# A change to a kernel

A Trainium2 kernel in raw Bass. Each change is traced through the code before it is run; then its result is given, and at the end why.

## The inputs

The reference program's inputs, by name, type and shape:

~~~text
x: float32 [4, 2048, 512]
ctx_1024: float32 [4, 77, 512]
L0_xattn_Wq: float32 [512, 512]
L0_xattn_Wo: float32 [512, 512]
L0_ffn_clip_x: float32 [1]
L0_ffn_clip_down: float32 [1]
L0_ffn_w_gate: float32 [1408, 512]
L0_ffn_w_up: float32 [1408, 512]
L0_ffn_w_down: float32 [512, 1408]
~~~

## The kernel

This version passes the check below. Parts that the changes do not touch are left out, as marked.

~~~python
from contextlib import ExitStack
import numpy as np
import concourse.bass as bass
from concourse import mybir
P = 128
F32 = mybir.dt.float32
F32R = mybir.dt.float32r
BF16 = mybir.dt.bfloat16
I8 = mybir.dt.int8
ACT = mybir.ActivationFunctionType
ALU = mybir.AluOpType
AX = mybir.AxisListType
RMAX = bass.bass_isa.ReduceOp.max
BATCH, SEQ, D = 4, 2048, 512
KEYS = 77
HEADS = 16
DH = D // HEADS
INNER = 1408
EPS = 1e-5
QMAX = 127.0
KT = D // P
HG = P // DH
GROUPS = D // P
TOK = 512
TT = TOK // P
BLOCKS = BATCH * SEQ // TOK
BPB = SEQ // TOK
TILES = BLOCKS * TT
IT = INNER // P
SM_SCALE = float(DH) ** -0.5
HELD_FROM = 12
STEPS = 4 * BLOCKS
assert GROUPS == 4 and TT == 4 and BPB % 2 == 0 and BLOCKS % 2 == 0
def held(b, p):
    if b is None or b < HELD_FROM:
        return p
    return 2 + b - HELD_FROM if b < BLOCKS - 1 else 0
HELD = [(HELD_FROM - 1, (HELD_FROM - 1) % 2), (BLOCKS - 1, held(BLOCKS - 1, 1))] + [
    (b, held(b, b % 2)) for b in range(HELD_FROM, BLOCKS - 1)]
NH = len(HELD)
ORDER = [b for b, _ in HELD] + list(range(BLOCKS - NH))
BUFFER = [HELD[k % NH][1] for k in range(BLOCKS)]
def after(eng, sem, n, cap=STEPS):
    if isinstance(n, int):
        if n <= 0:
            return
        n = min(n, cap)
    eng.wait_ge(sem, n)
class Chain:
    def __init__(self, eng, sem):
        self.eng, self.sem, self.n, self.base = eng, sem, 0, 0
    def step(self, ins):
        ins.then_inc(self.sem, 1)
        self.n += 1
        self.eng.wait_ge(self.sem, self.base + self.n)
    def enter_loop(self, u, per_turn):
        self.before, self.per = self.base + self.n, per_turn
        self.base, self.n = u * per_turn + self.before, 0
    def leave_loop(self, turns):
        assert self.n == self.per, self.n
        self.base, self.n = self.before + turns * self.per, 0
def xattn_ffn(nc, x, xT_all, ctxT, WqT, WoT, clip_x, clip_down, w_gate, w_up, w_down, ident, headmask, negsel, out):
    dram = lambda n, s, dt: nc.dram_tensor(n, s, dt, kind="Internal").ap()
    x1_d = dram("x1_d", [BLOCKS, P, TT, D], F32)
    h_d = dram("h_d", [BLOCKS, P, IT * TOK], F32)
    gu_d = dram("gu_d", [2 * IT, P, D], BF16)
    dn_d = dram("dn_d", [KT, P, INNER], BF16)
    dsc_d = dram("dsc_d", [KT, P, 1], F32)
    rs_d = dram("rs_d", [BLOCKS, TT, P, 1], F32)
    x_t = x.rearrange("b (n p t) d -> (b n) t p d", t=TT, p=P)
    x_k = xT_all.rearrange("(k p) (b t) -> b k p t", p=P, t=TOK)
    out_t = out.rearrange("b (n p t) d -> (b n) p t d", t=TT, p=P)
    with ExitStack() as top:
        keep = lambda n, s, dt=F32: top.enter_context(nc.sbuf_tensor(n, s, dt))
        sem = lambda n: top.enter_context(nc.semaphore(n))
        id32 = keep("id32", [P, P])
        id16 = keep("id16", [P, P], BF16)
        wscale = keep("wscale", [P, 2 * IT])
        dscale = keep("dscale", [P, D])
        sig = keep("sig", [P, 2])
        mom = keep("mom", [P, BLOCKS, TT, 4])
        x1_out = [sem(f"x1_out{g}") for g in range(TT)]
        x1_in = [sem(f"e_x1_in{p}") for p in range(2)]
        gu_in = [sem(f"e_gu_in{n}") for n in range(len(GU_CHUNKS))]
        dn_in = sem("e_dn_in")
        ds_in = sem("ds_in")
        with ExitStack() as ffn:
            keep2 = lambda n, s, dt=F32: ffn.enter_context(nc.sbuf_tensor(n, s, dt))
            gu = keep2("gu", [P, 2 * IT, KT, P], BF16)
            c8 = keep2("e_c8", [P, 2, TT, D], I8)
            sg = keep2("e_sg", [P, 2, TOK])
            keep2("e_pad", [P, 512])
            x1 = keep2("x1", [P, 2, TT, D])
            dn = keep2("dn", [P, KT, IT, P], BF16)
        with ExitStack() as early:
            keep1 = lambda n, s, dt=F32: early.enter_context(nc.sbuf_tensor(n, s, dt))
            xT = keep1("a_xT", [P, 2, 2, KT, TOK], F32R)
            wq = keep1("wq", [P, 2, KT, D], F32R)
            xs = keep1("a_xs", [P, RINGS, D])
            xt32 = keep1("a_xt32", [P, RINGX, TOK])
            attend(nc, x_t, x_k, ctxT, WqT, WoT, clip_x, clip_down, w_gate, w_up, w_down, ident, headmask, negsel,
                   x1_d, gu_d, dn_d, dsc_d, rs_d, id32, id16, wscale, dscale, sig, mom, xT, wq, xs, xt32,
                   gu, x1, dn, x1_out, x1_in, gu_in, dn_in, ds_in)
        with ExitStack() as ffn:
            keep2 = lambda n, s, dt=F32: ffn.enter_context(nc.sbuf_tensor(n, s, dt))
            keep2("f_early", [P, 4 * KT * TOK + 2 * KT * D + (RINGS + RINGX) * D])
            hmax = keep2("hmax", [P, IT])
            h = keep2("h", [P, 1 + BLOCKS - HELD_FROM, IT, TOK])
            expand(nc, x1_d, h_d, gu, c8, sg, x1, h, hmax, mom, sig, wscale, id32, id16, x1_out, x1_in, gu_in)
            contract(nc, h_d, x1_d, out_t, gu, dn, h, x1, hmax, sig, dscale, id32, dn_in, ds_in)
class Item:
    def __init__(self, n):
        self.n, self.block, self.g = n, n // GROUPS, n % GROUPS
        self.par, self.batch, self.ring = self.block % 2, self.block // BPB, n % RINGQ
RINGQ = 7
RINGS, RINGX = 2, 4
class Step:
    def __init__(self, i):
        self.i, self.raw = i, i % 2
        self.down = i >= 2 * IT
        self.row, c = divmod(i - 2 * IT, 2 * DCH) if self.down else (i, 0)
        self.measured = not self.down or c < DCH
        self.coded = not self.down or c >= DCH
        self.c = c % DCH if self.down else 0
        self.width = min(D, INNER - D * self.c) if self.down else D
        self.last = not self.down or c == DCH - 1
        self.code = i if not self.down else 2 * IT + DCH * self.row + self.c
        self.scale = i if not self.down else 2 * IT + self.row
        self.ring = self.code % 2
DCH = -(-INNER // D)
WSTEPS = 2 * IT + 2 * DCH * KT
WCODES = 2 * IT + DCH * KT
GU_CHUNKS = ((0, 4), (4, 8), (8, IT))
W_FIRST = 4
WARM_LOADS, WARM_MAX, WARM_CODES, WARM_TILE, WARM_TURNED, WARM_END, WARM_DOWN = 8, 9, 9, 1, 3, 9, 8
def attend(nc, x_t, x_k, ctxT, WqT, WoT, clip_x, clip_down, w_gate, w_up, w_down, ident, headmask, negsel,
           x1_d, gu_d, dn_d, dsc_d, rs_d, id32, id16, wscale, dscale, sig, mom, xT, wq, xs, xt32,
           gu, x1, dn, x1_out, x1_in, gu_in, dn_in, ds_in):
    PER = GROUPS * BPB
    NK = BATCH * KEYS
    with ExitStack() as st:
        sb = lambda n, s, dt=F32: st.enter_context(nc.sbuf_tensor(n, s, dt))
        ps = lambda n, s, dt=F32: st.enter_context(nc.psum_tensor(n, s, dt))
        sem = lambda n: st.enter_context(nc.semaphore(n))
        wo = sb("a_wo", [P, 2, KT, D], F32R)
        xr = sb("a_xr", [P, TT, D])
        with ExitStack() as pro:
            wc32 = pro.enter_context(nc.sbuf_tensor("p_wc32", [P, KT, D], F32))
        qT = sb("a_qT", [P, RINGQ, 2, TOK], F32R)
        with ExitStack() as pro:
            tmp = lambda n, s, dt=F32: pro.enter_context(nc.sbuf_tensor(n, s, dt))
# ... lines 152 to 174 left out
        with ExitStack() as pro:
            wo32 = pro.enter_context(nc.sbuf_tensor("p_wo32", [P, KT, D], F32))
# ... lines 177 to 188 left out
        epsb = sb("a_epsb", [P, 1])
        lnv = sb("a_lnv", [P, TT])
        r0 = sb("a_r0", [P, TT])
        rt = sb("a_rt", [P, TT])
        rs = sb("a_rs", [P, TT])
        S = ps("a_S", [P, 4, 512])
        Q = ps("a_Q", [P, 512])
        O = ps("a_O", [P, 512])
        A = ps("a_A", [P, 512])
        DN = ps("a_DN", [P, 512])
# ... lines 199 to 205 left out
        ds_out = sem("w_ds_out")
        cx_in, id_in, mask_in, clip_in, p_hi, p_lo, k_done, k_hi, k_lo, kbd_rdy, v_done, v_rdy, esig_rdy = (sem("p_" + n) for n in (
            "cx_in", "id_in", "mask_in", "clip_in", "hi", "lo", "k_done", "k_hi", "k_lo", "kbd_rdy", "v_done", "v_rdy", "esig_rdy"))
        w_measured, w_scaled, w_coded, w_cast = (sem("w_" + n) for n in ("measured", "scaled", "coded", "cast"))
        (w_in, c_in, cx_lo, wo_hi, wo_lo, consts, mx_zero, statted, r0_rdy, rs_rdy, rs_out, rsb_in, r_turned, rsb_rdy,
         xT_h, xT_l, q_done, q_scaled, qT_h, qT_l, scored, m_scored, maxed, m_turned, mT_rdy, exped,
         summed, valued, ln_done, rcp_rdy, att_rdy, aT_h, aT_l, projected, x1_rdy, mom_rdy, wsum, centred,
# ... lines 213 to 218 left out
        FIRST = -9
        SLOTS = range(FIRST, STEPS + 9)
        def at(k, lag):
            return Item(k + lag) if 0 <= k + lag < STEPS else None
        def projection(n):
            return O[:] if n.block < BLOCKS - 1 else S[:, n.g]
        def weight(i):
            return Step(i) if 0 <= i < WSTEPS else None
        def v_bank(b):
            return (DN, O)[b % 2]
        with nc.Block() as block:
# ... lines 230 to 327 left out
                def spread_k(b, j):
                    nc.gpsimd.tensor_scalar(kbd[:, b % 2, :, j], kt[:, b, 0].bitcast(F32), hmask[:, j:j + 1], None,
                                            ALU.mult).then_inc(kbd_rdy, 1)
# ... lines 331 to 365 left out
            def _(act):
                nc.scalar.preload_act_table_set("natural_log_exp_and_others")
                def split_wq(n):
                    act.wait_ge(wq_in[n], 16)
                    nc.scalar.activation(wr[:, 0, 2 * n:2 * n + 2], wq32[:, 2 * n:2 * n + 2], ACT.Copy).then_inc(p_hi, 1)
# ... lines 371 to 375 left out
                def copy_v(b):
                    act.wait_ge(v_done, b + 1)
                    nc.scalar.activation(v[:, b], v_bank(b)[0:KEYS], ACT.Copy).then_inc(v_rdy, 1)
# ... lines 379 to 382 left out
                for k in SLOTS:
# ... lines 384 to 417 left out
                    if (n := at(k, 4)):
                        after(act, scored, n.n - RINGQ + 1)
                        act.wait_ge(q_scaled, n.n + 1)
                        nc.scalar.activation(qT[:, n.ring, 0], q32[:], ACT.Copy).then_inc(qT_h, 1)
                    if 2 <= k + 5 < BATCH:
                        copy_v(k + 5)
                    if -1 <= k < KT - 1:
                        act.wait_ge(w_in, 16)
                        nc.scalar.activation(wo[:, 0, k + 1], wo32[:, k + 1], ACT.Copy).then_inc(wo_hi, 1)
                    if (w := weight(k - W_FIRST - 1)) and w.coded:
                        act.wait_ge(w_raw_in[w.raw], 16 * (w.i // 2 + 1))
                        act.wait_ge(w_scaled, w.scale + 1)
                        after(act, w_cast, w.code - 1)
                        nc.scalar.activation(wc[:, w.ring, 0:w.width], wraw[:, w.raw, 0:w.width], ACT.Copy,
                                             scale=winv[:, w.scale:w.scale + 1]).then_inc(w_coded, 1)
            @block.vector
            def _(dve):
# ... lines 435 to 451 left out
                for k in SLOTS:
# ... lines 453 to 490 left out
                    if (n := at(k, -8)):
                        t = xr[:, n.g]
                        dve.wait_ge(x1_rdy, n.n + 1)
                        own.step(nc.vector.bn_stats(bst1[:], t))
                        nc.vector.tensor_reduce(mom[:, n.block, n.g, 3:4], t, AX.X, ALU.min)
                        nc.vector.bn_aggr(mom[:, n.block, n.g, 0:2], bst1[:]).then_inc(mom_rdy, 1)
                    if k % 4 == 1 and (n := at(k, -1)):
                        dve.wait_ge(m_turned, n.block + 1)
                        nc.vector.tensor_copy(mT[:], A[:]).then_inc(mT_rdy, 1)
                    if (n := at(k, 4)):
# ... lines 501 to 661 left out
                            mm = nc.tensor.matmul(A[DH * h:DH * (h + 1)], v[:, now.batch, P * now.g + DH * h:P * now.g + DH * (h + 1)],
                                                  pr[:, h], start=True, stop=True)
                        mm.then_inc(valued, 1)
def expand(nc, x1_d, h_d, gu, c8, sg, x1, h, hmax, mom, sig, wscale, id32, id16, x1_out, x1_in, gu_in):
    GU = 3
    with ExitStack() as st:
        sb = lambda n, s, dt=F32: st.enter_context(nc.sbuf_tensor(n, s, dt))
        ps = lambda n, s, dt=F32: st.enter_context(nc.psum_tensor(n, s, dt))
        sem = lambda n: st.enter_context(nc.semaphore(n))
        lnv, r0, rt, rs, lo, hi = (sb("x_" + n, [P, TILES]) for n in ("lnv", "r0", "rt", "rs", "lo", "hi"))
        xmul = sb("x_mul", [P, TILES])
        xadd = sb("x_add", [P, TILES])
        gus = sb("x_gus", [P, 2 * IT])
        tmax, gmax, sx, inv, clip, epsb = (sb("x_" + n, [P, 1]) for n in ("tmax", "gmax", "sx", "inv", "clip", "epsb"))
        cb = sb("e_cb", [P, 2, TT, D], BF16)
        cT = sb("e_cT", [P, 2, KT, TOK], BF16)
        hm = sb("e_hm", [P, 2, IT])
        G = ps("e_G", [P, GU, TOK])
        U = ps("e_U", [P, GU, TOK])
        T = ps("e_T", [P, 2, 2 * TOK], BF16)
        s_eps, s_r0, s_tmax, s_gmax, s_own, s_aown, s_scale = (sem("x_" + n) for n in (
            "eps", "r0", "tmax", "gmax", "own", "aown", "scale"))
        h_out = [sem(f"e_h_out{p}") for p in range(2)]
        cT_rdy = [sem(f"e_cT_rdy{p}") for p in range(2)]
        coded, cast, first_cast, first_turned, first_even, first_odd, gated, upped, silued, h_rdy, h_maxed, s_acc = (sem("e_" + n) for n in (
            "coded", "cast", "first_cast", "first_turned", "first_even", "first_odd", "gated", "upped", "silued", "h_rdy", "h_maxed", "acc"))
        CHUNKS = GU_CHUNKS
        m4 = mom[:].rearrange("p b t m -> p (b t) m")
        mean, var, top, low = (m4[:, :, k] for k in range(4))
        def bank_before(t):
            return GU if t >= GU else (IT - max(s for s in range(IT) if s % GU == t % GU)) + t
        def run(engine, blk):
            for b in range(BLOCKS):
                blk(b // 2, b % 2)
        def number(u, p):
            return 2 * u + p if isinstance(u, int) else None
        def more(u, p):
            return number(u, p) != BLOCKS - 1
        def place(u, p):
            return held(number(u, p), p)
        with nc.Block() as block:
            @block.sync
            def _(sp):
                def turn(u, p):
                    b = 2 * u + p
                    sp.wait_ge(cast, b)
                    after(sp, upped, (b - 1) * IT, 1 << 30)
                    for t in range(TT):
                        sp.dma_start_transpose(cT[:, p, :, P * t:P * (t + 1)], cb[:, p, t]).then_inc(cT_rdy[p], 16)
                def blk(u, p):
                    b = 2 * u + p
                    if number(u, p) is None or number(u, p) < BLOCKS - 2:
                        sp.wait_ge(coded, (b + 1) * TT)
                        for g in range(TT):
                            sp.wait_ge(x1_out[g], 16 * (b + 3))
                        sp.dma_start(x1[:, p], x1_d[b + 2]).then_inc(x1_in[p], 16)
                    for a, z in CHUNKS:
                        if number(u, p) is None or number(u, p) < HELD_FROM:
                            sp.wait_ge(h_rdy, b * IT + z)
                            sp.dma_start(h_d[b, :, TOK * a:TOK * z], h[:, p, a:z].rearrange("p t n -> p (t n)")).then_inc(h_out[p], 16)
                        if a == 0 and more(u, p):
                            turn(u + p, 1 - p)
                run(sp, blk)
                for p in range(2):
                    sp.wait_ge(coded, (BLOCKS - 1 + p) * TT)
                    sp.dma_start(x1[:, p], x1_d[ORDER[p]]).then_inc(x1_in[p], 16)
                for p in range(2):
                    sp.wait_ge(x1_in[p], 16 * (BLOCKS // 2 + 1))
                for p in range(2):
                    sp.wait_ge(h_out[p], 16 * len(CHUNKS) * HELD_FROM // 2)
            @block.scalar
            def _(act):
                def code(u, p, t):
                    b = 2 * u + p
                    if t == 0:
                        act.wait_ge(x1_in[p], 16 * (u + 1))
                        if b == 1:
                            act.wait_ge(s_scale, 2)
                        if b == 2:
                            act.wait_ge(first_turned, TT)
                        after(act, cT_rdy[p], 16 * TT * (u - 1 + p), 1 << 30)
                    nc.scalar.activation(c8[:, p, t], x1[:, p, t], ACT.Identity, bias=xadd[:, bass.ds(b * TT + t, 1)],
                                         scale=xmul[:, bass.ds(b * TT + t, 1)]).then_inc(coded, 1)
                    if t == TT - 1 and b > 0:
                        act.wait_ge(coded, (b + 1) * TT)
                        nc.scalar.activation(cb[:, p], c8[:, p], ACT.Copy).then_inc(cast, 1)
                def blk(u, p):
                    b = 2 * u + p
                    for t in range(IT):
                        act.wait_ge(gated, b * IT + t + 1)
                        s = (p * IT + t) % 2
                        after(act, h_rdy, b * IT + t - 1, 1 << 30)
                        if b + t == 0:
                            act.wait_ge(s_acc, 1)
                        nc.scalar.activation(sg[:, s], G[:, t % GU], ACT.Silu, scale=gus[:, t:t + 1]).then_inc(silued, 1)
                        if more(u, p) and 1 <= t <= TT:
                            code(u + p, 1 - p, t - 1)
                act.wait_ge(s_eps, 1)
                nc.scalar.activation(lnv[:], var, ACT.Ln, bias=epsb[:, 0:1]).then_inc(s_aown, 1)
                act.wait_ge(s_aown, 1)
                nc.scalar.activation(r0[:], lnv[:], ACT.Exp, scale=-0.5).then_inc(s_r0, 1)
                nc.scalar.preload_act_table_set("silu_and_others")
                act.wait_ge(s_scale, 1)
                for t in range(TT):
                    code(0, 0, t)
                act.wait_ge(first_turned, TT)
                for k in (1, 3):
                    nc.scalar.activation(cT[:, 0, k], T[:, k % 2, TOK * (k // 2):TOK * (k // 2 + 1)], ACT.Copy).then_inc(first_odd, 1)
                run(act, blk)
            @block.vector
            def _(dve):
                own = Chain(dve, s_own)
                nc.vector.memset(epsb[:], EPS).then_inc(s_eps, 1)
                own.step(nc.vector.tensor_tensor(hi[:], top, mean, ALU.subtract))
                own.step(nc.vector.tensor_tensor(lo[:], mean, low, ALU.subtract))
                own.step(nc.vector.tensor_tensor(hi[:], hi[:], lo[:], ALU.max))
                own.step(nc.vector.reciprocal(clip[:], sig[:, 0:1]))
                dve.wait_ge(s_r0, 1)
                own.step(nc.vector.scalar_tensor_tensor(out=rt[:], in0=var, scalar=EPS, in1=r0[:], op0=ALU.add, op1=ALU.mult))
                own.step(nc.vector.scalar_tensor_tensor(out=rt[:], in0=rt[:], scalar=-0.5, in1=r0[:], op0=ALU.mult, op1=ALU.mult))
                own.step(nc.vector.scalar_tensor_tensor(out=rs[:], in0=rt[:], scalar=1.5, in1=r0[:], op0=ALU.add, op1=ALU.mult))
                own.step(nc.vector.tensor_tensor(hi[:], hi[:], rs[:], ALU.mult))
                nc.vector.tensor_reduce(tmax[:], hi[:], AX.X, ALU.max).then_inc(s_tmax, 1)
                own.step(nc.vector.tensor_scalar(rs[:], rs[:], clip[:, 0:1], QMAX, ALU.mult, ALU.mult))
                dve.wait_ge(s_gmax, 1)
                own.step(nc.vector.tensor_reduce(gmax[:], U[:, GU - 1, 0:P], AX.X, ALU.max))
                own.step(nc.vector.reciprocal(inv[:], gmax[:]))
                for a, z in ((0, TT), (TT, TILES)):
                    own.step(nc.vector.tensor_scalar(xmul[:, a:z], rs[:, a:z], inv[:, 0:1], None, ALU.mult))
                    nc.vector.scalar_tensor_tensor(out=xadd[:, a:z], in0=mean[:, a:z], scalar=-1.0, in1=xmul[:, a:z],
                                                   op0=ALU.mult, op1=ALU.mult).then_inc(s_scale, 1)
                own.step(nc.vector.tensor_scalar(sx[:], gmax[:], sig[:, 0:1], 1.0 / QMAX, ALU.mult, ALU.mult))
                own.step(nc.vector.tensor_scalar(gus[:], wscale[:], sx[:, 0:1], None, ALU.mult))
                nc.vector.memset(hmax[:], 0.0).then_inc(s_acc, 1)
                def blk(u, p):
                    b = 2 * u + p
                    for t in range(IT):
                        dve.wait_ge(silued, b * IT + t + 1)
                        dve.wait_ge(upped, b * IT + t + 1)
                        if t == 0 and number(u, p) not in range(HELD_FROM, BLOCKS - 1):
                            stored = HELD_FROM // 2 if number(u, p) == BLOCKS - 1 else u
                            after(dve, h_out[place(u, p)], 16 * len(CHUNKS) * stored, 1 << 30)
                        s = (p * IT + t) % 2
                        nc.vector.scalar_tensor_tensor(out=h[:, place(u, p), t], in0=U[:, t % GU], scalar=gus[:, IT + t:IT + t + 1],
                                                       in1=sg[:, s], op0=ALU.mult, op1=ALU.mult).then_inc(h_rdy, 1)
                        if t > 0:
                            dve.wait_ge(h_rdy, b * IT + t)
                            nc.vector.tensor_reduce(hm[:, p, t - 1:t], h[:, place(u, p), t - 1], AX.X, ALU.max, apply_absolute_value=True)
                    dve.wait_ge(h_rdy, b * IT + IT)
                    nc.vector.tensor_reduce(hm[:, p, IT - 1:IT], h[:, place(u, p), IT - 1], AX.X, ALU.max,
                                            apply_absolute_value=True).then_inc(h_maxed, 1)
                    dve.wait_ge(h_maxed, b + 1)
                    dve.wait_ge(s_acc, b + 1)
                    nc.vector.tensor_tensor(hmax[:], hmax[:], hm[:, p], ALU.max).then_inc(s_acc, 1)
                for t in range(TT):
                    dve.wait_ge(coded, t + 1)
                    nc.vector.tensor_copy(cb[:, 0, t], c8[:, 0, t]).then_inc(first_cast, 1)
                dve.wait_ge(first_turned, TT)
                for k in (0, 2):
                    nc.vector.tensor_copy(cT[:, 0, k], T[:, k % 2, TOK * (k // 2):TOK * (k // 2 + 1)]).then_inc(first_even, 1)
                for g in range(TT):
                    dve.wait_ge(x1_out[g], 16 * BLOCKS)
                run(dve, blk)
            @block.tensor
            def _(pe):
                def blk(u, p):
                    b = 2 * u + p
                    after(pe, cT_rdy[p], 16 * TT * (u + p), 1 << 30)
                    for t in range(IT):
                        if number(u, p) == 0:
                            for n, (a, z) in enumerate(CHUNKS):
                                if t == a:
                                    pe.wait_ge(gu_in[n], 32)
                        n = b * IT + t - bank_before(t) + 1
                        after(pe, silued, n, 1 << 30)
                        for k in range(KT):
                            if b + t == 0:
                                pe.wait_ge(first_odd if k % 2 else first_even, k // 2 + 1)
                            mm = nc.tensor.matmul(G[:, t % GU], gu[:, t, k], cT[:, p, k], start=(k == 0), stop=(k == KT - 1))
                        mm.then_inc(gated, 1)
                        after(pe, h_rdy, n, 1 << 30)
                        for k in range(KT):
                            mm = nc.tensor.matmul(U[:, t % GU], gu[:, IT + t, k], cT[:, p, k],
                                                  start=(k == 0), stop=(k == KT - 1))
                        mm.then_inc(upped, 1)
                def warm(n):
                    for _ in range(n):
                        nc.tensor.matmul(G[:, GU - 1], gu[:, 0, 0], gu[:, 0].rearrange("p k n -> p (k n)"), start=True, stop=True)
                pe.wait_ge(gu_in[0], 32)
                warm(WARM_MAX)
                pe.wait_ge(s_tmax, 1)
                nc.tensor.transpose(U[:, GU - 1, 0:P], tmax[:].to_broadcast([P, P]), id32[:]).then_inc(s_gmax, 1)
                warm(WARM_CODES)
                for t in range(TT):
                    pe.wait_ge(first_cast, t + 1)
                    for k in range(KT):
                        mm = nc.tensor.transpose(T[:, k % 2, TOK * (k // 2) + P * t:TOK * (k // 2) + P * (t + 1)],
                                                 cb[:, 0, t, P * k:P * (k + 1)], id16[:])
                    mm.then_inc(first_turned, 1)
                    warm(WARM_TILE if t < TT - 1 else WARM_TURNED)
                run(pe, blk)
                pe.wait_ge(h_rdy, BLOCKS * IT - 2)
                warm(WARM_END)
def contract(nc, h_d, x1_d, out_t, gu, dn, h, x1, hmax, sig, dscale, id32, dn_in, ds_in):
    with ExitStack() as st:
        sb = lambda n, s, dt=F32: st.enter_context(nc.sbuf_tensor(n, s, dt))
        ps = lambda n, s, dt=F32: st.enter_context(nc.psum_tensor(n, s, dt))
        sem = lambda n: st.enter_context(nc.semaphore(n))
        tmax, gmax, sh = (sb("h_" + n, [P, 1]) for n in ("tmax", "gmax", "sh"))
        hinv = sb("h_inv", [P, 1])
        dns = sb("h_dns", [P, D])
        c8 = sb("c_c8", [P, 2, IT, TOK], I8)
        cb = gu[:].rearrange("p t k n -> p (t k n)").rearrange("p (b t n) -> p b t n", b=2, t=IT)
        z = sb("c_z", [P, 2, TT, D])
        y = sb("c_y", [P, 2, D])
        Y = ps("c_Y", [P, 2 * TT, D])
        s_tmax, s_gmax, s_hinv, s_own = (sem("h_" + n) for n in ("tmax", "gmax", "hinv", "own"))
        h_in = [[sem(f"c_h_in{n}{b}") for b in range(NH)] for n in range(2)]
        x1_in = [sem(f"c_x1_in{r}") for r in range(4)]
        y_out = [sem(f"c_y_out{r}") for r in range(4)]
        last_out = sem("c_last_out")
        coded, cast, downed, scaled, added, last_added = (sem("c_" + n) for n in (
            "coded", "cast", "downed", "scaled", "added", "last_added"))
        CH = ((0, 6), (6, IT))
        FIRST_CH = ((0, 1), (1, 2), (2, 4), (4, 6), (6, 8), (8, IT))
        LAST = BLOCKS - 1
        def pieces(k):
            return FIRST_CH if k == 0 else CH
        def upto(k, tile):
            return sum(len(pieces(b)) for b in range(k)) + sum(hi <= tile for _, hi in pieces(k))
        def ring(k):
            return x1[:, k % 4] if k % 4 < 2 else z[:, k % 4 - 2]
        with nc.Block() as block:
            @block.sync
            def _(sp):
                def load_x1(k):
                    sp.dma_start(ring(k), x1_d[ORDER[k]]).then_inc(x1_in[k % 4], 16)
                load_x1(2)
                load_x1(3)
                for k in range(BLOCKS + 1):
                    if k < BLOCKS - NH:
                        for n, (a, e) in enumerate(CH):
                            sp.wait_ge(coded, upto(k, e))
                            sp.dma_start(h[:, BUFFER[k], a:e].rearrange("p t n -> p (t n)"),
                                         h_d[ORDER[k + NH], :, TOK * a:TOK * e]).then_inc(h_in[n][k % NH], 16)
                    if k >= 2:
                        sp.wait_ge(added, (k - 1) * TT)
                        sp.dma_start(out_t[ORDER[k - 2]], ring(k - 2)).then_inc(y_out[(k - 2) % 4], 16)
                    if 3 <= k < LAST:
                        sp.wait_ge(y_out[(k - 3) % 4], 16 * ((k - 3) // 4 + 1))
                        load_x1(k + 1)
                for t in range(TT):
                    sp.wait_ge(last_added, t + 1)
                    sp.dma_start(out_t[ORDER[LAST], :, t], ring(LAST)[:, t]).then_inc(last_out, 16)
                for r in range(4):
                    sp.wait_ge(y_out[r], 16 * len(range(r, LAST, 4)))
                sp.wait_ge(last_out, 16 * TT)
            def residual_in(eng, k):
                if k >= 2:
                    eng.wait_ge(x1_in[k % 4], 16 * (k // 4 + (k % 4 >= 2)))
            @block.gpsimd
            def _(pool):
                for k in range(LAST):
                    residual_in(pool, k)
                    for t in range(TT):
                        i = k * TT + t
                        pool.wait_ge(scaled, i + 1)
                        nc.gpsimd.tensor_tensor(ring(k)[:, t], ring(k)[:, t], y[:, i % 2], ALU.add).then_inc(added, 1)
            @block.scalar
            def _(act):
                act.wait_ge(s_hinv, 1)
                for k in range(BLOCKS):
                    if k >= 2:
                        act.wait_ge(cast, upto(k - 2, IT))
                    for lo, hi in pieces(k):
                        if k >= NH:
                            act.wait_ge(h_in[CH.index((lo, hi))][k % NH], 16 * (k // NH))
                        nc.scalar.activation(c8[:, k % 2, lo:hi], h[:, BUFFER[k], lo:hi], ACT.Copy, scale=hinv[:, 0:1]).then_inc(coded, 1)
            @block.vector
            def _(dve):
                own = Chain(dve, s_own)
                def to_bf16(k):
                    after(dve, downed, (k - 1) * TT, 1 << 30)
                    for lo, hi in pieces(k):
                        dve.wait_ge(coded, upto(k, hi))
                        nc.vector.tensor_copy(cb[:, k % 2, lo:hi], c8[:, k % 2, lo:hi]).then_inc(cast, 1)
                def scale(k):
                    for t in range(TT):
                        i = k * TT + t
                        after(dve, added, min(i - 1, LAST * TT), 1 << 30)
                        dve.wait_ge(downed, i + 1)
                        nc.vector.tensor_tensor(y[:, i % 2], Y[:, TT * (k % 2) + t], dns[:], ALU.mult).then_inc(scaled, 1)
                        if k == LAST:
                            dve.wait_ge(scaled, i + 1)
                            if t == 0:
                                residual_in(dve, k)
                            nc.vector.tensor_tensor(ring(k)[:, t], ring(k)[:, t], y[:, i % 2], ALU.add).then_inc(last_added, 1)
                            dve.wait_ge(last_added, t + 1)
                own.step(nc.vector.tensor_reduce(tmax[:], hmax[:], AX.X, ALU.max))
                nc.vector.memset(gmax[:], 0.0).then_inc(s_tmax, 1)
                dve.wait_ge(s_gmax, 1)
                own.step(nc.vector.tensor_reduce(gmax[:], Y[:, 2 * TT - 1, 0:P], AX.X, ALU.max))
                dve.wait_ge(ds_in, 16)
                own.step(nc.vector.tensor_scalar(sh[:], gmax[:], sig[:, 1:2], 1.0 / QMAX, ALU.mult, ALU.mult))
                nc.vector.reciprocal(hinv[:], sh[:]).then_inc(s_hinv, 1)
                own.step(nc.vector.tensor_scalar(dns[:], dscale[:], sh[:, 0:1], None, ALU.mult))
                to_bf16(0)
                for k in range(BLOCKS):
                    if k < LAST:
                        to_bf16(k + 1)
                    scale(k)
            @block.tensor
            def _(pe):
                pe.wait_ge(s_tmax, 1)
                nc.tensor.transpose(Y[:, 2 * TT - 1, 0:P], tmax[:].to_broadcast([P, P]), id32[:]).then_inc(s_gmax, 1)
                pe.wait_ge(dn_in, 16)
                for _ in range(WARM_DOWN):
                    nc.tensor.matmul(Y[:, 2 * TT - 2], dn[:, 0, 0], dn[:, :, 0], start=True, stop=True)
                pe.wait_ge(s_hinv, 1)
                for j in range(IT):
                    pe.wait_ge(cast, upto(0, max(hi for lo, hi in FIRST_CH if lo <= j)))
                    for t in range(TT):
                        mm = nc.tensor.matmul(Y[:, t], cb[:, 0, j, P * t:P * (t + 1)], dn[:, :, j],
                                              start=(j == 0), stop=(j == IT - 1))
                        if j == IT - 1:
                            mm.then_inc(downed, 1)
                for k in range(1, BLOCKS):
                    for t in range(TT):
                        after(pe, scaled, (k - 2) * TT + t + 1, 1 << 30)
                        for j in range(IT):
                            if t == 0:
                                pe.wait_ge(cast, upto(k, CH[j >= CH[0][1]][1]))
                            mm = nc.tensor.matmul(Y[:, TT * (k % 2) + t], cb[:, k % 2, j, P * t:P * (t + 1)], dn[:, :, j],
                                                  start=(j == 0), stop=(j == IT - 1))
                        mm.then_inc(downed, 1)
def kernel(x, ctx_1024, L0_xattn_Wq, L0_xattn_Wo, L0_ffn_clip_x, L0_ffn_clip_down, L0_ffn_w_gate, L0_ffn_w_up, L0_ffn_w_down):
    import concourse.bacc as bacc
# ... lines 999 to 1001 left out
    negsel = np.tile(np.eye(DH, GROUPS, dtype=np.float32) * -1.0, (HG, 1))
# ... lines 1003 to 1006 left out
        "ident": np.eye(P, dtype=np.float32), "headmask": headmask, "negsel": negsel,
    }
    arrays = {"in_" + n: np.ascontiguousarray(a) for n, a in arrays.items()}
    nc = bacc.Bacc("TRN2", target_bir_lowering=False, num_devices=1)
    args = [nc.dram_tensor(n, a.shape, mybir.dt.from_np(a.dtype), kind="ExternalInput").ap() for n, a in arrays.items()]
    args.append(nc.dram_tensor("out_0", (BATCH, SEQ, D), F32, kind="ExternalOutput").ap())
    xattn_ffn(nc, *args)
# ... lines 1014 to 1016 left out
~~~

## The check

Each version is built for the chip and then run in the instruction-level simulator with its race detector on. The run must end, and the outputs must be finite and agree with the reference within bounds. A version can fail by a data race, a semaphore race, a deadlock, NaN or inf, wrong values, a read of memory that it has not written, or a refusal by the build. The simulator fills memory that was never written with NaN and refuses most reads of bytes that still belong to an earlier tile.

## Change 1, to the kernel above

~~~diff
--- before.py
+++ after.py
@@ -79,6 +79,9 @@
         dscale = keep("dscale", [P, D])
         sig = keep("sig", [P, 2])
         mom = keep("mom", [P, BLOCKS, TT, 4])
+        xlnv, xr0, xrt, xrs, xlo, xhi = (keep("x_" + n, [P, TILES]) for n in ("lnv", "r0", "rt", "rs", "lo", "hi"))
+        clip = keep("x_clip", [P, 1])
+        spread = (xlnv, xr0, xrt, xrs, xlo, xhi, clip)
         x1_out = [sem(f"x1_out{g}") for g in range(TT)]
         x1_in = [sem(f"e_x1_in{p}") for p in range(2)]
         gu_in = [sem(f"e_gu_in{n}") for n in range(len(GU_CHUNKS))]
@@ -99,14 +102,14 @@
             xs = keep1("a_xs", [P, RINGS, D])
             xt32 = keep1("a_xt32", [P, RINGX, TOK])
             attend(nc, x_t, x_k, ctxT, WqT, WoT, clip_x, clip_down, w_gate, w_up, w_down, ident, headmask, negsel,
-                   x1_d, gu_d, dn_d, dsc_d, rs_d, id32, id16, wscale, dscale, sig, mom, xT, wq, xs, xt32,
+                   x1_d, gu_d, dn_d, dsc_d, rs_d, id32, id16, wscale, dscale, sig, mom, spread, xT, wq, xs, xt32,
                    gu, x1, dn, x1_out, x1_in, gu_in, dn_in, ds_in)
         with ExitStack() as ffn:
             keep2 = lambda n, s, dt=F32: ffn.enter_context(nc.sbuf_tensor(n, s, dt))
             keep2("f_early", [P, 4 * KT * TOK + 2 * KT * D + (RINGS + RINGX) * D])
-            hmax = keep2("hmax", [P, IT])
+            hmax = keep2("hmax", [P, 3, IT])
             h = keep2("h", [P, 1 + BLOCKS - HELD_FROM, IT, TOK])
-            expand(nc, x1_d, h_d, gu, c8, sg, x1, h, hmax, mom, sig, wscale, id32, id16, x1_out, x1_in, gu_in)
+            expand(nc, x1_d, h_d, gu, c8, sg, x1, h, hmax, mom, spread, sig, wscale, id32, id16, x1_out, x1_in, gu_in)
             contract(nc, h_d, x1_d, out_t, gu, dn, h, x1, hmax, sig, dscale, id32, dn_in, ds_in)
 class Item:
     def __init__(self, n):
@@ -132,12 +135,16 @@
 WCODES = 2 * IT + DCH * KT
 GU_CHUNKS = ((0, 4), (4, 8), (8, IT))
 W_FIRST = 4
-WARM_LOADS, WARM_MAX, WARM_CODES, WARM_TILE, WARM_TURNED, WARM_END, WARM_DOWN = 8, 9, 9, 1, 3, 9, 8
+WARM_LOADS, WARM_LEFT, WARM_MAX, WARM_CODES, WARM_TILE, WARM_TURNED, WARM_END, WARM_DOWN = 8, 8, 4, 8, 1, 3, 7, 7
 def attend(nc, x_t, x_k, ctxT, WqT, WoT, clip_x, clip_down, w_gate, w_up, w_down, ident, headmask, negsel,
-           x1_d, gu_d, dn_d, dsc_d, rs_d, id32, id16, wscale, dscale, sig, mom, xT, wq, xs, xt32,
+           x1_d, gu_d, dn_d, dsc_d, rs_d, id32, id16, wscale, dscale, sig, mom, spread, xT, wq, xs, xt32,
            gu, x1, dn, x1_out, x1_in, gu_in, dn_in, ds_in):
     PER = GROUPS * BPB
     NK = BATCH * KEYS
+    xlnv, xr0, xrt, xrs, xlo, xhi, clip = spread
+    m4 = mom[:].rearrange("p b t m -> p (b t) m")
+    FRONT = slice(0, TILES - TT)
+    mean, var, top, low = (m4[:, FRONT, k] for k in range(4))
     with ExitStack() as st:
         sb = lambda n, s, dt=F32: st.enter_context(nc.sbuf_tensor(n, s, dt))
         ps = lambda n, s, dt=F32: st.enter_context(nc.psum_tensor(n, s, dt))
@@ -206,6 +213,7 @@
         ds_out = sem("w_ds_out")
         cx_in, id_in, mask_in, clip_in, p_hi, p_lo, k_done, k_hi, k_lo, kbd_rdy, v_done, v_rdy, esig_rdy = (sem("p_" + n) for n in (
             "cx_in", "id_in", "mask_in", "clip_in", "hi", "lo", "k_done", "k_hi", "k_lo", "kbd_rdy", "v_done", "v_rdy", "esig_rdy"))
+        xl_own, xr0_rdy = sem("a_xl_own"), sem("a_xr0_rdy")
         w_measured, w_scaled, w_coded, w_cast = (sem("w_" + n) for n in ("measured", "scaled", "coded", "cast"))
         (w_in, c_in, cx_lo, wo_hi, wo_lo, consts, mx_zero, statted, r0_rdy, rs_rdy, rs_out, rsb_in, r_turned, rsb_rdy,
          xT_h, xT_l, q_done, q_scaled, qT_h, qT_l, scored, m_scored, maxed, m_turned, mT_rdy, exped,
@@ -421,6 +429,11 @@
                         nc.scalar.activation(qT[:, n.ring, 0], q32[:], ACT.Copy).then_inc(qT_h, 1)
                     if 2 <= k + 5 < BATCH:
                         copy_v(k + 5)
+                    if k == STEPS + 3:
+                        act.wait_ge(mom_rdy, STEPS - TT)
+                        nc.scalar.activation(xlnv[:, FRONT], var, ACT.Ln, bias=epsb[:, 0:1]).then_inc(xl_own, 1)
+                        act.wait_ge(xl_own, 1)
+                        nc.scalar.activation(xr0[:, FRONT], xlnv[:, FRONT], ACT.Exp, scale=-0.5).then_inc(xr0_rdy, 1)
                     if -1 <= k < KT - 1:
                         act.wait_ge(w_in, 16)
                         nc.scalar.activation(wo[:, 0, k + 1], wo32[:, k + 1], ACT.Copy).then_inc(wo_hi, 1)
@@ -494,6 +507,21 @@
                         own.step(nc.vector.bn_stats(bst1[:], t))
                         nc.vector.tensor_reduce(mom[:, n.block, n.g, 3:4], t, AX.X, ALU.min)
                         nc.vector.bn_aggr(mom[:, n.block, n.g, 0:2], bst1[:]).then_inc(mom_rdy, 1)
+                    if k == STEPS + 3:
+                        dve.wait_ge(mom_rdy, STEPS - TT)
+                        own.step(nc.vector.reciprocal(clip[:], sig[:, 0:1]))
+                        own.step(nc.vector.tensor_tensor(xhi[:, FRONT], top, mean, ALU.subtract))
+                        own.step(nc.vector.tensor_tensor(xlo[:, FRONT], mean, low, ALU.subtract))
+                        own.step(nc.vector.tensor_tensor(xhi[:, FRONT], xhi[:, FRONT], xlo[:, FRONT], ALU.max))
+                        dve.wait_ge(xr0_rdy, 1)
+                        own.step(nc.vector.scalar_tensor_tensor(out=xrt[:, FRONT], in0=var, scalar=EPS, in1=xr0[:, FRONT],
+                                                                op0=ALU.add, op1=ALU.mult))
+                        own.step(nc.vector.scalar_tensor_tensor(out=xrt[:, FRONT], in0=xrt[:, FRONT], scalar=-0.5, in1=xr0[:, FRONT],
+                                                                op0=ALU.mult, op1=ALU.mult))
+                        own.step(nc.vector.scalar_tensor_tensor(out=xrs[:, FRONT], in0=xrt[:, FRONT], scalar=1.5, in1=xr0[:, FRONT],
+                                                                op0=ALU.add, op1=ALU.mult))
+                        own.step(nc.vector.tensor_tensor(xhi[:, FRONT], xhi[:, FRONT], xrs[:, FRONT], ALU.mult))
+                        own.step(nc.vector.tensor_scalar(xrs[:, FRONT], xrs[:, FRONT], clip[:, 0:1], QMAX, ALU.mult, ALU.mult))
                     if k % 4 == 1 and (n := at(k, -1)):
                         dve.wait_ge(m_turned, n.block + 1)
                         nc.vector.tensor_copy(mT[:], A[:]).then_inc(mT_rdy, 1)
@@ -662,20 +690,25 @@
                             mm = nc.tensor.matmul(A[DH * h:DH * (h + 1)], v[:, now.batch, P * now.g + DH * h:P * now.g + DH * (h + 1)],
                                                   pr[:, h], start=True, stop=True)
                         mm.then_inc(valued, 1)
-def expand(nc, x1_d, h_d, gu, c8, sg, x1, h, hmax, mom, sig, wscale, id32, id16, x1_out, x1_in, gu_in):
+                pe.wait_ge(q_scaled, STEPS)
+                pe.wait_ge(gu_in[0], 32)
+                for _ in range(WARM_LEFT):
+                    nc.tensor.matmul(Q[:], gu[:, 0, 0], gu[:, 0].rearrange("p k n -> p (k n)"), start=True, stop=True)
+def expand(nc, x1_d, h_d, gu, c8, sg, x1, h, hmax, mom, spread, sig, wscale, id32, id16, x1_out, x1_in, gu_in):
     GU = 3
     with ExitStack() as st:
         sb = lambda n, s, dt=F32: st.enter_context(nc.sbuf_tensor(n, s, dt))
         ps = lambda n, s, dt=F32: st.enter_context(nc.psum_tensor(n, s, dt))
         sem = lambda n: st.enter_context(nc.semaphore(n))
-        lnv, r0, rt, rs, lo, hi = (sb("x_" + n, [P, TILES]) for n in ("lnv", "r0", "rt", "rs", "lo", "hi"))
+        lnv, r0, rt, rs, lo, hi, clip = spread
+        REST = slice(TILES - TT, TILES)
         xmul = sb("x_mul", [P, TILES])
         xadd = sb("x_add", [P, TILES])
         gus = sb("x_gus", [P, 2 * IT])
-        tmax, gmax, sx, inv, clip, epsb = (sb("x_" + n, [P, 1]) for n in ("tmax", "gmax", "sx", "inv", "clip", "epsb"))
+        tmax, gmax, sx, inv, epsb = (sb("x_" + n, [P, 1]) for n in ("tmax", "gmax", "sx", "inv", "epsb"))
         cb = sb("e_cb", [P, 2, TT, D], BF16)
         cT = sb("e_cT", [P, 2, KT, TOK], BF16)
-        hm = sb("e_hm", [P, 2, IT])
+        hm = hmax
         G = ps("e_G", [P, GU, TOK])
         U = ps("e_U", [P, GU, TOK])
         T = ps("e_T", [P, 2, 2 * TOK], BF16)
@@ -757,9 +790,9 @@
                         if more(u, p) and 1 <= t <= TT:
                             code(u + p, 1 - p, t - 1)
                 act.wait_ge(s_eps, 1)
-                nc.scalar.activation(lnv[:], var, ACT.Ln, bias=epsb[:, 0:1]).then_inc(s_aown, 1)
+                nc.scalar.activation(lnv[:, REST], var[:, REST], ACT.Ln, bias=epsb[:, 0:1]).then_inc(s_aown, 1)
                 act.wait_ge(s_aown, 1)
-                nc.scalar.activation(r0[:], lnv[:], ACT.Exp, scale=-0.5).then_inc(s_r0, 1)
+                nc.scalar.activation(r0[:, REST], lnv[:, REST], ACT.Exp, scale=-0.5).then_inc(s_r0, 1)
                 nc.scalar.preload_act_table_set("silu_and_others")
                 act.wait_ge(s_scale, 1)
                 for t in range(TT):
@@ -772,17 +805,19 @@
             def _(dve):
                 own = Chain(dve, s_own)
                 nc.vector.memset(epsb[:], EPS).then_inc(s_eps, 1)
-                own.step(nc.vector.tensor_tensor(hi[:], top, mean, ALU.subtract))
-                own.step(nc.vector.tensor_tensor(lo[:], mean, low, ALU.subtract))
-                own.step(nc.vector.tensor_tensor(hi[:], hi[:], lo[:], ALU.max))
-                own.step(nc.vector.reciprocal(clip[:], sig[:, 0:1]))
+                own.step(nc.vector.tensor_tensor(hi[:, REST], top[:, REST], mean[:, REST], ALU.subtract))
+                own.step(nc.vector.tensor_tensor(lo[:, REST], mean[:, REST], low[:, REST], ALU.subtract))
+                own.step(nc.vector.tensor_tensor(hi[:, REST], hi[:, REST], lo[:, REST], ALU.max))
                 dve.wait_ge(s_r0, 1)
-                own.step(nc.vector.scalar_tensor_tensor(out=rt[:], in0=var, scalar=EPS, in1=r0[:], op0=ALU.add, op1=ALU.mult))
-                own.step(nc.vector.scalar_tensor_tensor(out=rt[:], in0=rt[:], scalar=-0.5, in1=r0[:], op0=ALU.mult, op1=ALU.mult))
-                own.step(nc.vector.scalar_tensor_tensor(out=rs[:], in0=rt[:], scalar=1.5, in1=r0[:], op0=ALU.add, op1=ALU.mult))
-                own.step(nc.vector.tensor_tensor(hi[:], hi[:], rs[:], ALU.mult))
+                own.step(nc.vector.scalar_tensor_tensor(out=rt[:, REST], in0=var[:, REST], scalar=EPS, in1=r0[:, REST],
+                                                        op0=ALU.add, op1=ALU.mult))
+                own.step(nc.vector.scalar_tensor_tensor(out=rt[:, REST], in0=rt[:, REST], scalar=-0.5, in1=r0[:, REST],
+                                                        op0=ALU.mult, op1=ALU.mult))
+                own.step(nc.vector.scalar_tensor_tensor(out=rs[:, REST], in0=rt[:, REST], scalar=1.5, in1=r0[:, REST],
+                                                        op0=ALU.add, op1=ALU.mult))
+                own.step(nc.vector.tensor_tensor(hi[:, REST], hi[:, REST], rs[:, REST], ALU.mult))
                 nc.vector.tensor_reduce(tmax[:], hi[:], AX.X, ALU.max).then_inc(s_tmax, 1)
-                own.step(nc.vector.tensor_scalar(rs[:], rs[:], clip[:, 0:1], QMAX, ALU.mult, ALU.mult))
+                own.step(nc.vector.tensor_scalar(rs[:, REST], rs[:, REST], clip[:, 0:1], QMAX, ALU.mult, ALU.mult))
                 dve.wait_ge(s_gmax, 1)
                 own.step(nc.vector.tensor_reduce(gmax[:], U[:, GU - 1, 0:P], AX.X, ALU.max))
                 own.step(nc.vector.reciprocal(inv[:], gmax[:]))
@@ -792,27 +827,40 @@
                                                    op0=ALU.mult, op1=ALU.mult).then_inc(s_scale, 1)
                 own.step(nc.vector.tensor_scalar(sx[:], gmax[:], sig[:, 0:1], 1.0 / QMAX, ALU.mult, ALU.mult))
                 own.step(nc.vector.tensor_scalar(gus[:], wscale[:], sx[:, 0:1], None, ALU.mult))
-                nc.vector.memset(hmax[:], 0.0).then_inc(s_acc, 1)
+                nc.vector.memset(hm[:, 2], 0.0).then_inc(s_acc, 1)
+                def late(b, t):
+                    return b == BLOCKS - 1 and t == IT - 1
+                def measure_h(b, p, t):
+                    dve.wait_ge(h_rdy, b * IT + t + 1)
+                    nc.vector.tensor_reduce(hm[:, p, t:t + 1], h[:, place(b // 2, p), t], AX.X, ALU.max, apply_absolute_value=True)
                 def blk(u, p):
                     b = 2 * u + p
                     for t in range(IT):
-                        dve.wait_ge(silued, b * IT + t + 1)
-                        dve.wait_ge(upped, b * IT + t + 1)
+                        if not late(b, t):
+                            dve.wait_ge(silued, b * IT + t + 1)
+                            dve.wait_ge(upped, b * IT + t + 1)
                         if t == 0 and number(u, p) not in range(HELD_FROM, BLOCKS - 1):
                             stored = HELD_FROM // 2 if number(u, p) == BLOCKS - 1 else u
                             after(dve, h_out[place(u, p)], 16 * len(CHUNKS) * stored, 1 << 30)
                         s = (p * IT + t) % 2
+                        if late(b, t):
+                            measure_h(b, p, t - 1)
+                            dve.wait_ge(silued, b * IT + t + 1)
+                            dve.wait_ge(upped, b * IT + t + 1)
                         nc.vector.scalar_tensor_tensor(out=h[:, place(u, p), t], in0=U[:, t % GU], scalar=gus[:, IT + t:IT + t + 1],
                                                        in1=sg[:, s], op0=ALU.mult, op1=ALU.mult).then_inc(h_rdy, 1)
-                        if t > 0:
-                            dve.wait_ge(h_rdy, b * IT + t)
-                            nc.vector.tensor_reduce(hm[:, p, t - 1:t], h[:, place(u, p), t - 1], AX.X, ALU.max, apply_absolute_value=True)
+                        if t > 0 and not late(b, t):
+                            measure_h(b, p, t - 1)
+                    if b == BLOCKS - 1:
+                        dve.wait_ge(h_rdy, b * IT + IT)
+                        nc.vector.tensor_reduce(hm[:, p, IT - 1:IT], h[:, place(u, p), IT - 1], AX.X, ALU.max, apply_absolute_value=True)
+                        return
                     dve.wait_ge(h_rdy, b * IT + IT)
                     nc.vector.tensor_reduce(hm[:, p, IT - 1:IT], h[:, place(u, p), IT - 1], AX.X, ALU.max,
                                             apply_absolute_value=True).then_inc(h_maxed, 1)
                     dve.wait_ge(h_maxed, b + 1)
                     dve.wait_ge(s_acc, b + 1)
-                    nc.vector.tensor_tensor(hmax[:], hmax[:], hm[:, p], ALU.max).then_inc(s_acc, 1)
+                    nc.vector.tensor_tensor(hm[:, 2], hm[:, 2], hm[:, p], ALU.max).then_inc(s_acc, 1)
                 for t in range(TT):
                     dve.wait_ge(coded, t + 1)
                     nc.vector.tensor_copy(cb[:, 0, t], c8[:, 0, t]).then_inc(first_cast, 1)
@@ -889,6 +937,9 @@
             return FIRST_CH if k == 0 else CH
         def upto(k, tile):
             return sum(len(pieces(b)) for b in range(k)) + sum(hi <= tile for _, hi in pieces(k))
+        HALF = D // 2
+        def half(e):
+            return Y[:, TT * (LAST % 2) + TT - 1, 0:HALF] if e == 0 else Y[:, TT - TT * (LAST % 2), 0:HALF]
         def ring(k):
             return x1[:, k % 4] if k % 4 < 2 else z[:, k % 4 - 2]
         with nc.Block() as block:
@@ -910,12 +961,16 @@
                     if 3 <= k < LAST:
                         sp.wait_ge(y_out[(k - 3) % 4], 16 * ((k - 3) // 4 + 1))
                         load_x1(k + 1)
-                for t in range(TT):
+                for t in range(TT - 1):
                     sp.wait_ge(last_added, t + 1)
                     sp.dma_start(out_t[ORDER[LAST], :, t], ring(LAST)[:, t]).then_inc(last_out, 16)
+                for e in range(2):
+                    cols = slice(HALF * e, HALF * (e + 1))
+                    sp.wait_ge(last_added, TT + e)
+                    sp.dma_start(out_t[ORDER[LAST], :, TT - 1, cols], ring(LAST)[:, TT - 1, cols]).then_inc(last_out, 16)
                 for r in range(4):
                     sp.wait_ge(y_out[r], 16 * len(range(r, LAST, 4)))
-                sp.wait_ge(last_out, 16 * TT)
+                sp.wait_ge(last_out, 16 * (TT + 1))
             def residual_in(eng, k):
                 if k >= 2:
                     eng.wait_ge(x1_in[k % 4], 16 * (k // 4 + (k % 4 >= 2)))
@@ -948,6 +1003,8 @@
                 def scale(k):
                     for t in range(TT):
                         i = k * TT + t
+                        if k == LAST and t == TT - 1:
+                            break
                         after(dve, added, min(i - 1, LAST * TT), 1 << 30)
                         dve.wait_ge(downed, i + 1)
                         nc.vector.tensor_tensor(y[:, i % 2], Y[:, TT * (k % 2) + t], dns[:], ALU.mult).then_inc(scaled, 1)
@@ -957,8 +1014,17 @@
                                 residual_in(dve, k)
                             nc.vector.tensor_tensor(ring(k)[:, t], ring(k)[:, t], y[:, i % 2], ALU.add).then_inc(last_added, 1)
                             dve.wait_ge(last_added, t + 1)
-                own.step(nc.vector.tensor_reduce(tmax[:], hmax[:], AX.X, ALU.max))
-                nc.vector.memset(gmax[:], 0.0).then_inc(s_tmax, 1)
+                    if k == LAST:
+                        t = TT - 1
+                        for e in range(2):
+                            i = k * TT + t + e
+                            cols = slice(HALF * e, HALF * (e + 1))
+                            dve.wait_ge(downed, i + 1)
+                            nc.vector.tensor_tensor(y[:, 1, cols], half(e), dns[:, cols], ALU.mult).then_inc(scaled, 1)
+                            dve.wait_ge(scaled, i + 1)
+                            nc.vector.tensor_tensor(ring(k)[:, t, cols], ring(k)[:, t, cols], y[:, 1, cols], ALU.add).then_inc(last_added, 1)
+                            dve.wait_ge(last_added, t + e + 1)
+                nc.vector.tensor_reduce(tmax[:], hmax[:].rearrange("p a t -> p (a t)"), AX.X, ALU.max).then_inc(s_tmax, 1)
                 dve.wait_ge(s_gmax, 1)
                 own.step(nc.vector.tensor_reduce(gmax[:], Y[:, 2 * TT - 1, 0:P], AX.X, ALU.max))
                 dve.wait_ge(ds_in, 16)
@@ -988,6 +1054,15 @@
                 for k in range(1, BLOCKS):
                     for t in range(TT):
                         after(pe, scaled, (k - 2) * TT + t + 1, 1 << 30)
+                        if k == LAST and t == TT - 1:
+                            for e in range(2):
+                                if e == 1:
+                                    pe.wait_ge(scaled, (LAST - 1) * TT + 1)
+                                for j in range(IT):
+                                    mm = nc.tensor.matmul(half(e), cb[:, k % 2, j, P * t:P * (t + 1)], dn[:, 2 * e:2 * e + 2, j],
+                                                          start=(j == 0), stop=(j == IT - 1))
+                                mm.then_inc(downed, 1)
+                            break
                         for j in range(IT):
                             if t == 0:
                                 pe.wait_ge(cast, upto(k, CH[j >= CH[0][1]][1]))
@@ -1007,7 +1082,7 @@
         "ident": np.eye(P, dtype=np.float32), "headmask": headmask, "negsel": negsel,
     }
     arrays = {"in_" + n: np.ascontiguousarray(a) for n, a in arrays.items()}
-    nc = bacc.Bacc("TRN2", target_bir_lowering=False, num_devices=1)
+    nc = bacc.Bacc("TRN2", target_bir_lowering=False, num_devices=1, dynamic_dma_scratch_size=2048)
     args = [nc.dram_tensor(n, a.shape, mybir.dt.from_np(a.dtype), kind="ExternalInput").ap() for n, a in arrays.items()]
     args.append(nc.dram_tensor("out_0", (BATCH, SEQ, D), F32, kind="ExternalOutput").ap())
     xattn_ffn(nc, *args)
~~~

### Trace

1. The diff, hunk by hunk.
 - Top level: `x_lnv`..`x_hi` [P,64] and `x_clip` [P,1] move from `expand` to `keep`, bundled as `spread`.
 - `spread` is passed to `attend` and `expand`; `hmax` becomes [P,3,IT].
 - The warm-up counts change and `WARM_LEFT` = 8 is new; `attend` gets `FRONT` = 0..59 and four views of `mom`.
 - Two semaphores, `xl_own` and `xr0_rdy`.
 - ACT slot `k == STEPS + 3`: Ln and Exp into `xlnv`, `xr0`.
 - DVE in the same slot: the clip reciprocal, spread, Newton step and scaling over `FRONT`.
 - PE at the end of `attend`: 8 matmuls into `Q` from `gu`.
 - `expand`: the prologue covers only `REST` = 60..63; `hm = hmax`, row 2 accumulates; the last tile of block 15 is reordered and its merge removed.
 - `contract`: the last token tile is split into two column halves in banks 7 and 0; `tmax` reduces three rows; the gmax memset goes.
 - Builder: `dynamic_dma_scratch_size=2048`.

2. Does the slot exist, and are 60 tiles finished in it? STEPS = 64, SLOTS runs -9..72, so k = 67 occurs. On DVE `at(67, -8)` is item 59, whose `bn_aggr(...).then_inc(mom_rdy, 1)` is the 60th increment and sits directly above `dve.wait_ge(mom_rdy, STEPS - TT)`, which waits for 60. Item n maps to block n//4, g n%4, so tiles 0..59 are blocks 0..14, exactly `FRONT`. The min reduction carries no increment but precedes `bn_aggr` on the same strict FIFO engine; the old `hm` reductions relied on one later increment in the same way, and DVE itself is the reader here. The min reduction and `bn_aggr` of items 60..63 write block 15 of `mom` in slots 68..71, disjoint bytes.

3. Who writes `mom[..., 2]` (`top`) and `sig`? Those lines are left out. The printed `t = xr[:, n.g]` group writes columns 0:2 and 3:4 only. A writer running after slot 67 for item 59 would break the read, but nothing printed shows one. This stays an unseen dependency, and no verdict can rest on it.

4. Can ACT and DVE block each other in slot 67? ACT waits `mom_rdy` 60, incremented on DVE before DVE's own wait on `xr0_rdy`. DVE's four intermediate steps each wait only on its own chain. After the ACT hunk, `-1 <= k < 3` is false and `weight(62)` is None since WSTEPS = 22 + 24 = 46, so nothing printed behind it feeds DVE. Just before it, `at(67, 4)` is None. ACT's Exp follows `act.wait_ge(xl_own, 1)`, covering its read of `xlnv`. `epsb` here is the existing `a_epsb`, and the Ln/Exp table set is preloaded. No cycle shows in the printed lines.

5. Is each DVE step in the slot ordered? Every result is an `own.step`, waited before its reader: `xhi`, `xlo`, then the max, `xrt` twice, `xrs`, `xhi`, then `xrs` by `clip`. `own` belongs to the unrolled loop, so ten further counts only shift the later waits of that same object. The product with `xrs` precedes the clip scaling, as formerly.

6. PE tail: may `Q` and `gu` be used there? `q_scaled` reaches 64 once every Q has been evacuated; ACT's `q_scaled, n.n + 1` confirms one count per item. Chunk 0 holds gate tiles 0..3, and `gu_in[0]` at 32 is the same test `expand` applies before the same `gu[:, 0]` operand. `gu` lies over `xT` (gu 22528 bytes inside xT's 32768), so its load must follow the xT reads; that load is unseen, but waiting for its completion suffices for this reader. The tail follows all other printed PE work, so it withholds nothing PE was to signal. The operands are bf16, N = 512, one bank.

7. `expand` prologue: does every full-width read find data? `hi` is reduced over 64 columns: 0..59 from `attend`, 60..63 from `REST`. `rs` likewise, scaled by `clip` in both ranges. `xmul` for (0,4) and (4,64) then reads complete `rs`. The removed reciprocal is replaced by the one in `attend`, across the block boundary. `tensor_scalar` on `rs[:, REST]` follows the waited product. Good.

8. `hm`: b = 0 writes row 0, b = 1 row 1, merging into row 2 with `s_acc` 2 then 3; b = 14 brings it to 16. Row 0 is rewritten at b = 2 after the in-order merge of b = 0. For b = 15, row 1 is filled and not merged. At t = 10 `measure_h(15, 1, 9)` waits h_rdy 165 + 10 = 175, already issued at t = 9; then silued and upped 176. The final reduction waits 176. Nothing waits `s_acc` 17. `contract` reduces rows 0, 1, 2, all 33 elements written; row 0 merely repeats block 14. ACT still waits only `s_acc` 1.

9. `contract`, last tile. LAST = 15: half(0) = Y bank 7 columns 0:256, half(1) = bank 0. Bank 7 was last used by k = 13, t = 3; PE's `after` value is 13·4 + 3 + 1 = 56, which is that scale. Bank 0 holds k = 14, t = 0, and `scaled` ≥ 57 is its read. So neither bank has a DVE reader when PE starts. Cast waits for all j were passed at t = 0. `dn[:, 2e:2e+2, j]` gives 256 columns in the layout of the old 512. Increments: downed 64, 65; DVE waits i + 1 = 64, 65. scaled becomes 64, 65, matched by its waits.

10. `y[:, 1]` reuse: i = 61 wrote it, and DVE's add was awaited through `last_added` 2; Pool's reads ended before `added` 60, awaited at i = 61. The halves use different columns. `last_added` goes 4, 5; SP waits 4, 5. Output DMAs: 3 + 2, total 80 = 16·5. Dropping the `gmax` memset is harmless, because the later reduction overwrites `gmax` before any read; `s_tmax` now sits on the reduction that makes `tmax`.

11. Space in `contract`, bytes per partition: id32 512, id16 256, wscale 88, dscale 2048, sig 8, mom 1024, spread 1540, f_early 61440, hmax 132, h 112640, four scalars 16, dns 2048, c8 11264, z 16384, y 4096. Sum 213496. With the Trainium skill's 16 KiB descriptor scratch, about 212,800 remain, and this would not fit; with 2048 reserved, about 227,000 remain. The scratch option pays for the growth; `attend` grows by 1540 against 14336 freed.

12. Does the smaller scratch harm Pool DMAs? The skill ties the carveout to descriptors generated by GpSimd. Printed DMAs all come from `sp`; Pool's lines in `attend` are partly left out, so this cannot be decided.

13. Weighing. No printed line yields a fault. The riskiest new access is PE's write to bank 0 in the last tile, closed by `pe.wait_ge(scaled, (LAST - 1) * TT + 1)`. Residual doubt lies in the unseen writer of `top` and in the scratch size. The forecast is a pass.

Verdict before the run: it passes the check (chance of passing: 80 in 100).

### Result

The version passed the check. It also gave the right result on a Trainium2 chip.

## Why change 1 passed

A near version failed with a data race:

~~~text
PsumBankConflict: PSUM bank conflict (core 0): PE WRITE(c_Y) and the earlier DVE READ(c_Y) both use PSUM bank 0, partitions 0-31, and nothing orders them: the earlier instruction is DVE instruction #1389 and engine PE is only synchronized with DVE instructions through #1388.
Prior Instruction I-13760 : DVE TensorTensor wait:S[c_downed]>=57 out=[dt.float32@c_y_set:[[1024, 128], [1, 512]]] in=[dt.float32@c_Y_set:[[4096, 128], [1, 512]], dt.float32@h_dns_set:[[512, 128], [1, 512]]] op=AluOpType.mult  update:S[c_scaled]++1
[cut]
~~~

From that version to this one:

~~~diff
--- before.py
+++ after.py
@@ -1057,4 +1057,6 @@
                         if k == LAST and t == TT - 1:
                             for e in range(2):
+                                if e == 1:
+                                    pe.wait_ge(scaled, (LAST - 1) * TT + 1)
                                 for j in range(IT):
                                     mm = nc.tensor.matmul(half(e), cb[:, k % 2, j, P * t:P * (t + 1)], dn[:, 2 * e:2 * e + 2, j],
~~~

The version holds where the last token tile is split. With `LAST` = 15, `half(0)` is `Y` bank 7 and `half(1)` is bank 0. The general guard, `after(pe, scaled, (k - 2) * TT + t + 1, 1 << 30)`, gives 13·4 + 3 + 1 = 56, the `scale` read of bank 7 for block 13. That is enough for the first half only. Bank 0 was last read for block 14, tile 0, whose increment brings `scaled` to 14·4 + 1 = 57. `pe.wait_ge(scaled, (LAST - 1) * TT + 1)` waits for exactly 57.

The near version lacks those two lines. Its message names the DVE `TensorTensor` I-13760, which waits `c_downed` >= 57, reads `c_Y` and increments `c_scaled`: block 14, tile 0. PE is synchronized only through DVE instruction #1388 while the reader is #1389. Those numbers do not count `scaled` increments, since the copies of `to_bf16(15)` lie between the 56th and the 57th; on `scaled`, PE has waited for 56 where this read needs 57. The checker therefore reports bank 0 as unordered.

The values come from the code. The conflict comes from the message. The Trainium skill's PSUM page agrees that two engines on one bank and quadrant at once raise an error and are not arbitrated. The near version on a chip: not run.

The trace in hindsight. The forecast was right. Step 9 decided it: it set 56 against bank 7 and `scaled` 57 against bank 0, and step 13 named the very line that the near version lacks. Step 5 is false in "ten further counts": the slot has four `own.step` calls before `dve.wait_ge(xr0_rdy, 1)` and five after, nine in all. The later waits shift by nine, and the finding stands. The other counts recompute, among them 46 weight steps, `downed` and `scaled` 64 and 65, 80 for `last_out`, and 213496 bytes. Steps 3, 6 and 12 rested partly on left-out lines: the writer of `mom` column 2, the load of `gu`, and Pool's use of the smaller scratch. The pass shows that none of the three failed in the checked run.

To carry over. When a split matmul sends part of its output to a PSUM bank other than the loop's usual one, compute the semaphore value of that bank's own last reader; the loop's existing wait was computed for the usual bank and may stop short of it.
